# A change to a kernel

A Trainium2 kernel in Tile for eight cores. Each change is traced through the code before it is run; then its result is given, and at the end why.

## The inputs

From the reference program:

~~~python
kernel_name = 'mk_flamingo_gated_d1_seqx_r4_e34afb'
~~~

The reference program's inputs, by name, type and shape, before any split over the cores:

~~~text
x: bfloat16 [2, 1024, 256]
ctx_1024: bfloat16 [2, 77, 256]
g_xattn: bfloat16 [1]
g_ffn: bfloat16 [1]
L0_xattn_Wq: bfloat16 [256, 256]
L0_xattn_bq: bfloat16 [256]
L0_xattn_Wk: bfloat16 [256, 256]
L0_xattn_bk: bfloat16 [256]
L0_xattn_Wv: bfloat16 [256, 256]
L0_xattn_bv: bfloat16 [256]
L0_xattn_Wo: bfloat16 [256, 256]
L0_xattn_bo: bfloat16 [256]
L0_ffn_router_w: bfloat16 [8, 256]
L0_ffn_w1: bfloat16 [8, 256, 1024]
L0_ffn_b1: bfloat16 [8, 1024]
L0_ffn_w2: bfloat16 [8, 1024, 256]
L0_ffn_b2: bfloat16 [8, 256]
~~~

## The kernel

This version passes the check below.

~~~python
import numpy as np
import ml_dtypes
import concourse.tile as tile
from concourse import bass, mybir
from concourse.libnrt import (
    PhysicalAddress,
    get_dma_mask_from_physical,
    logical_to_physical_core_id,
)
F32 = mybir.dt.float32
BF16 = mybir.dt.bfloat16
ALU = mybir.AluOpType
ACT = mybir.ActivationFunctionType
AX = mybir.AxisListType
NK = 77
NKP = 80
NITER = 4
CAP = 384
SL = 64
GROUPS = [list(range(8))]
PIECES = ((0, 4), (4, 8), (8, 10))
def input_shard_spec():
    return {
        "x": ("core_a", ("core_b", "hbm"), None),
        "ctx_1024": ("core_a", None, None),
    }
def _consts():
    p = np.arange(128)
    c = np.arange(128)
    ca = np.concatenate(
        [np.eye(128), (p[:, None] // 16 == np.arange(8)[None, :])], axis=1
    ).astype(ml_dtypes.bfloat16)
    cb = np.concatenate(
        [
            -np.eye(128),
            (p[:, None] % 16 == np.arange(16)[None, :]),
            (p[:, None] <= c[None, :]),
            np.tile(-64.0 * np.arange(8)[None, :], (128, 1)),
            np.full((128, 8), SL + 0.5),
        ],
        axis=1,
    ).astype(ml_dtypes.bfloat16)
    iota = np.tile(np.arange(1, 513)[None, :], (128, 1)).astype(np.float16)
    cf = np.concatenate(
        [
            np.tile(np.arange(8)[None, :], (128, 1)),
            np.tile(64.0 * np.arange(8)[None, :], (128, 1)),
        ],
        axis=1,
    ).astype(np.float32)
    return ca, cb, iota, cf
def kernel(tc: tile.TileContext, ins: dict, outs: list) -> None:
    nc = tc.nc
    V, S, G, T, SP = nc.vector, nc.scalar, nc.gpsimd, nc.tensor, nc.sync
    ca_n, cb_n, iota_n, cf_n = _consts()
    cad = nc.inline_tensor(ca_n, name="ca_d")
    cbd = nc.inline_tensor(cb_n, name="cb_d")
    iod = nc.inline_tensor(iota_n, name="io_d")
    cfd = nc.inline_tensor(cf_n, name="cf_d")
    tabd = nc.inline_tensor(
        (np.arange(8)[None, :] < np.arange(8)[:, None]).astype(np.float32), name="ctab"
    )
    ins = {k: v[tuple(slice(None) for _ in v.shape)] for k, v in ins.items()}
    x_d, ctx_d = ins["x"], ins["ctx_1024"]
    out = outs[0][:, :, :]
    with (
        tc.sbuf_pool(name="sb", bufs=1) as sb,
        tc.psum_pool(name="ps", bufs=1) as pp,
    ):
        def bank(i, shape, dt=F32):
            return pp.tile(shape, dt, tag=f"b{i}", name=f"ps{i}")
        ca = sb.tile([128, 136], BF16, name="ca")
        cb = sb.tile([128, 288], BF16, name="cb")
        iota = sb.tile([128, 512], mybir.dt.float16, name="iota")
        cf = sb.tile([128, 16], F32, name="cf")
        ident, maskk = ca[:, 0:128], ca[:, 128:136]
        nident, ind16, tri, m64 = cb[:, 0:128], cb[:, 128:144], cb[:, 144:272], cb[:, 272:288]
        iota8, c64 = cf[:, 0:8], cf[:, 8:16]
        xt = sb.tile([128, 2, 256], BF16, name="xt")
        ct = sb.tile([128, 256], BF16, name="ct")
        wq = sb.tile([128, 2, 256], BF16, name="wq")
        wk = sb.tile([128, 2, 256], BF16, name="wk")
        wv = sb.tile([128, 2, 256], BF16, name="wv")
        wo = sb.tile([128, 2, 256], BF16, name="wo")
        rq = sb.tile([1, 256], BF16, name="rq")
        rk = sb.tile([1, 256], BF16, name="rk")
        rv = sb.tile([1, 256], BF16, name="rv")
        ro = sb.tile([1, 264], BF16, name="ro")
        rog = sb.tile([128, 264], BF16, name="rog")
        gt = sb.tile([128, 2], BF16, name="gt")
        sm_rows = sb.tile([98, 128], BF16, name="sm_rows")
        w1 = sb.tile([128, 8, 2, 1024], BF16, name="w1")
        w2 = sb.tile([128, 8, 8, 256], BF16, name="w2")
        msk = sb.tile([1, 8], F32, name="msk")
        ones = sb.tile([128, 256], BF16, name="ones")
        neg = sb.tile([128, 128], BF16, name="neg")
        nmean = sb.tile([128, 128], BF16, name="nmean")
        mhalf = sb.tile([128, 2], F32, name="mhalf")
        kblk = sb.tile([128, 2, NKP, 16], BF16, name="kblk")
        vblk = sb.tile([128, 2, NKP, 16], BF16, name="vblk")
        mskx = sb.tile([1, 8, 128], BF16, name="mskx")
        allr = [sb.tile([64, 7, 256], BF16, name=f"allr{i}") for i in range(4)]
        def half(name):
            return ins[name].rearrange("(k p) d -> p k d", p=128)
        G.memset(mhalf[:], -0.5)
        G.dma_start(
            sm_rows[0:16, :], ins["L0_ffn_router_w"].rearrange("e (k p) -> (e k) p", p=128)
        )
        G.dma_start(
            sm_rows[16:32, :], ins["L0_ffn_b2"].rearrange("e (k p) -> (e k) p", p=128)
        )
        SP.dma_start(xt[:], x_d[0].rearrange("(t p) d -> p t d", p=128))
        S.dma_start(ca[:], cad[:])
        SP.dma_start(ct[:NK, :], ctx_d[0])
        S.dma_start(wk[:], half("L0_xattn_Wk"))
        SP.dma_start(rk[:], ins["L0_xattn_bk"].unsqueeze(0))
        SP.dma_start(wq[:], half("L0_xattn_Wq"))
        SP.dma_start(rq[:], ins["L0_xattn_bq"].unsqueeze(0))
        SP.dma_start(wv[:], half("L0_xattn_Wv"))
        SP.dma_start(rv[:], ins["L0_xattn_bv"].unsqueeze(0))
        SP.dma_start(cb[:], cbd[:])
        SP.dma_start(wo[:], half("L0_xattn_Wo"))
        SP.dma_start(
            sm_rows[32:96, :], ins["L0_ffn_b1"].rearrange("e (t f) -> (e t) f", f=128)
        )
        SP.dma_start(
            sm_rows[96:98, :], ins["L0_xattn_bo"].rearrange("(k p) -> k p", p=128)
        )
        SP.dma_start(gt[:, 0:1], ins["g_xattn"].unsqueeze(0).to_broadcast([128, 1]))
        SP.dma_start(gt[:, 1:2], ins["g_ffn"].unsqueeze(0).to_broadcast([128, 1]))
        for e in range(8):
            SP.dma_start(
                w1[:, e], ins["L0_ffn_w1"][e].rearrange("(k p) f -> p k f", p=128)
            )
            SP.dma_start(
                w2[:, e], ins["L0_ffn_w2"][e].rearrange("(t p) d -> p t d", p=128)
            )
            if e == 0:
                SP.dma_start(ro[:, 0:256], ins["L0_xattn_bo"].unsqueeze(0))
                SP.dma_start(cf[:], cfd[:])
                SP.dma_start(iota[:], iod[:])
                pid = SP.partition_id()
                SP.dma_start(msk[:], tabd[bass.ds(pid, 1), :])
        def stats(nm):
            st = sb.tile([128, 2, 6], F32, name=nm + "st")
            mv = sb.tile([128, 2, 2], F32, name=nm + "mv")
            ve = sb.tile([128, 2], F32, name=nm + "ve")
            rs = sb.tile([128, 2], F32, name=nm + "rs")
            return st, mv, ve, rs
        st, mv, ve, rs = stats("ln1")
        st2, mv2, ve2, rs2 = stats("ln2")
        kT1 = sb.tile([128, NK], BF16, name="kT1")
        ctT = sb.tile([128, 2, NK], BF16, name="ctT")
        ksum = sb.tile([128, 2], F32, name="ksum")
        kbar = sb.tile([128, 2, 8], BF16, name="kbar")
        xn = sb.tile([128, 2, 256], BF16, name="xn")
        xnT = sb.tile([128, 2, 256], BF16, name="xnT")
        qT = sb.tile([128, 2, 256], BF16, name="qT")
        tg = sb.tile([128, 2], F32, name="tg")
        smx = sb.tile([128, 2, 16, 8], F32, name="smx")
        mb = sb.tile([128, 2, 16], F32, name="mb")
        s7 = sb.tile([128, 2, 16], F32, name="s7")
        mx = sb.tile([128, 2, 16], F32, name="mx")
        t0 = sb.tile([128, 2, 16], F32, name="t0")
        rc = sb.tile([128, 2, 16], F32, name="rc")
        dl = sb.tile([128, 2, 8, 16], BF16, name="dl")
        R = [[sb.tile([128, b - a, 128], BF16, name=f"r{t}{a}") for a, b in PIECES] for t in range(2)]
        M = [[sb.tile([128, b - a, 128], BF16, name=f"m{t}{a}") for a, b in PIECES] for t in range(2)]
        vT = sb.tile([128, 2, NK], BF16, name="vT")
        tT = sb.tile([128, 98], BF16, name="tT")
        b1T = tT[:, 32:96]
        rwT = tT[:, 0:16].rearrange("p (e k) -> p e k", k=2)
        b2T = tT[:, 16:32].rearrange("p (e k) -> p e k", k=2)
        rwc = sb.tile([128, 2, 8], BF16, name="rwc")
        woT = sb.tile([128, 2, 256], BF16, name="woT")
        wor = sb.tile([128, 2, 8], BF16, name="wor")
        sd = sb.tile([128, 2], F32, name="sd")
        lgx = sb.tile([128, 2, 8], F32, name="lgx")
        vw = sb.tile([128, 10, 264], BF16, name="vw")
        xc = sb.tile([128, 2, 256], BF16, name="xc")
        nmu = sb.tile([128, 2], F32, name="nmu")
        oh = sb.tile([128, 2, 8], BF16, name="oh")
        ls = sb.tile([128, 2, 8], F32, name="ls")
        m8 = sb.tile([128, 2, 8], F32, name="m8")
        ix = sb.tile([128, 2, 8], mybir.dt.uint32, name="ix")
        th = sb.tile([128, 2, 8], F32, name="th")
        lm = sb.tile([128, 2, 8], F32, name="lm")
        sd2 = sb.tile([128, 2], F32, name="sd2")
        gs = sb.tile([128, 2], F32, name="gs")
        dw = sb.tile([128, 2, 128], BF16, name="dw")
        flag = sb.tile([1, 1], mybir.dt.int32, name="flag")
        se = sb.tile([128, 2], F32, name="se")
        pr = sb.tile([128, 2], F32, name="pr")
        wt = sb.tile([128, 2], F32, name="wt")
        g1 = sb.tile([128, 2, 8], F32, name="g1")
        g2 = sb.tile([128, 2], F32, name="g2")
        PT = sb.tile([128, 4, 256], BF16, name="PT")
        yw = sb.tile([128, 4, 256], BF16, name="yw")
        res = [sb.tile([128, 256], BF16, name=f"res{t}") for t in range(2)]
        with tc.manual_schedule(
            engines={
                mybir.EngineType.PE,
                mybir.EngineType.DVE,
                mybir.EngineType.Activation,
                mybir.EngineType.Pool,
            }
        ):
            V.memset(ones[:], 1.0)
            V.memset(neg[:], -1.0 / 128)
            for blk in (kblk, vblk):
                V.memset(blk[:, 0, :, 8:16], 0.0)
                V.memset(blk[:, 1, :, 0:8], 0.0)
                V.memset(blk[:, 0, NK:, 0:8], 0.0)
                V.memset(blk[:, 1, NK:, 8:16], 0.0)
            V.memset(nmean[:], -1.0 / 256)
            V.memset(smx[:, :, :, 7:8], -1.0)
            pre = sb.tile([1, 1], F32, name="pre")
            S.activation(pre[:], ones[0:1, 0:1], ACT.Gelu)
            warm = bank(7, [128, 256])
            def dummy(n):
                for _ in range(n):
                    T.matmul(warm[:], ones[:, :128], ones[:], start=True, stop=True)
            dummy(11)
            for t in range(2):
                V.bn_stats(st[:, t, :], xt[:, t, :])
                V.bn_aggr(mv[:, t, :], st[:, t, :])
                V.tensor_scalar(ve[:, t : t + 1], mv[:, t, 1:2], 1e-5, None, ALU.add)
                G.tensor_tensor(
                    rs[:, t : t + 1], ve[:, t : t + 1], mhalf[:, t : t + 1], ALU.pow
                )
            ctp = bank(0, [128, 2, NKP], BF16)
            for k in range(2):
                T.transpose(
                    ctp[:, k, :NK], ct[:NK, k * 128 : (k + 1) * 128], ident[:NK, :NK]
                )
            S.copy(ctT[:], ctp[:, :, :NK])
            dummy(3)
            def proj_t(ps, w, r):
                for m in range(2):
                    for k in range(2):
                        T.matmul(
                            ps[:, m, :],
                            w[:, k, m * 128 : (m + 1) * 128],
                            ctT[:, k, :],
                            start=(m == 0 and k == 0),
                            stop=False,
                            skip_group_check=True,
                        )
                for m in range(2):
                    T.matmul(
                        ps[:, m, :],
                        r[:, m * 128 : (m + 1) * 128],
                        ones[0:1, :NK],
                        start=False,
                        stop=True,
                        skip_group_check=True,
                    )
            kps = bank(1, [128, 2, NK])
            proj_t(kps, wk, rk)
            S.copy(kT1[:], kps[:, 1, :])
            def normed(t):
                V.tensor_scalar(
                    xn[:, t, :],
                    xt[:, t, :],
                    mv[:, t, 0:1],
                    rs[:, t : t + 1],
                    ALU.subtract,
                    ALU.mult,
                )
            normed(0)
            V.tensor_tensor(
                kblk[:, 0, :NK, 0:8],
                kps[:, 0, :].unsqueeze(2).to_broadcast([128, NK, 8]),
                maskk.unsqueeze(1).to_broadcast([128, NK, 8]),
                ALU.mult,
            )
            G.tensor_tensor(
                kblk[:, 1, :NK, 8:16],
                kT1[:].unsqueeze(2).to_broadcast([128, NK, 8]),
                maskk.unsqueeze(1).to_broadcast([128, NK, 8]),
                ALU.mult,
            )
            normed(1)
            xtp = [bank(2, [128, 2, 128], BF16), bank(0, [128, 2, 128], BF16)]
            qps = [bank(3, [128, 2, 128]), bank(4, [128, 2, 128])]
            def flip_x(t):
                for k in range(2):
                    T.transpose(
                        xtp[t][:, k, :], xn[:, t, k * 128 : (k + 1) * 128], ident
                    )
                S.copy(xnT[:, :, t * 128 : (t + 1) * 128], xtp[t][:])
            dummy(1)
            flip_x(0)
            for t in range(2):
                for m in range(2):
                    T.matmul(
                        qps[t][:, m, :],
                        rq[:, m * 128 : (m + 1) * 128],
                        ones[0:1, :128],
                        start=(m == 0),
                        stop=False,
                        skip_group_check=True,
                    )
            def q_proj(t):
                for m in range(2):
                    for k in range(2):
                        T.matmul(
                            qps[t][:, m, :],
                            wq[:, k, m * 128 : (m + 1) * 128],
                            xnT[:, k, t * 128 : (t + 1) * 128],
                            start=False,
                            stop=(k == 1),
                            skip_group_check=True,
                        )
                S.activation(
                    qT[:, :, t * 128 : (t + 1) * 128], qps[t][:], ACT.Copy, scale=0.25
                )
            V.tensor_reduce(ksum[:], kps[:], AX.X, ALU.add)
            for m in range(2):
                V.tensor_scalar(
                    kbar[:, m, :], maskk, ksum[:, m : m + 1], 1.0 / NK, ALU.mult, ALU.mult
                )
            SPB = ((5, 6, 3, 1), (5, 3, 4, 5))
            PB = ((0, 1), (3, 4))
            both = []
            P = [[None] * 3, [None] * 3]
            spt = {}
            def score(t, j):
                sp_ = bank(SPB[t][j], [128, NK, 4])
                T.matmul(
                    sp_[:],
                    qT[:, j // 2, t * 128 : (t + 1) * 128],
                    kblk[:, j // 2, :NK, j * 4 : j * 4 + 4],
                    start=True,
                    stop=True,
                )
                spt[t, j] = sp_
            def red(t, j):
                V.tensor_reduce(
                    smx[:, t, j * 4 : j * 4 + 4, 0:7],
                    spt[t, j][:].rearrange("p (j g) h -> p h g j", g=7),
                    AX.X,
                    ALU.max,
                )
            def p_scores(t, pi):
                a, b = PIECES[pi]
                if pi == 2:
                    if not both:
                        both.append(bank(2, [128, 4, 128]))
                    pb = both[0][:, 2 * t : 2 * t + 2, :]
                else:
                    pb = bank(PB[t][pi], [128, 4, 128])
                for i in range(a, b):
                    for m in range(2):
                        T.matmul(
                            pb[:, i - a, :],
                            kblk[:, m, i * 8 : i * 8 + 8, :].rearrange("p k h -> p (k h)"),
                            qT[:, m, t * 128 : (t + 1) * 128],
                            start=(i == a and m == 0 and (t == 0 or pi != 2)),
                            stop=False,
                            skip_group_check=True,
                        )
                P[t][pi] = pb
            mpt = []
            kwb = []
            def keep_warm(n):
                if not kwb:
                    kwb.append(bank(7, [128, 256]))
                for _ in range(n):
                    T.matmul(kwb[0][:], ones[:, :128], ones[:], start=True, stop=True)
            def mean_scores():
                mps = bank(6, [128, 2, 16])
                for t in range(2):
                    for m in range(2):
                        T.matmul(
                            mps[:, t, m * 8 : (m + 1) * 8],
                            qT[:, m, t * 128 : (t + 1) * 128],
                            kbar[:, m, :],
                            start=(t == 0 and m == 0),
                            stop=True,
                            skip_group_check=True,
                        )
                mpt.append(mps)
            def mean_bound():
                V.tensor_scalar(mb[:], mpt[0][:], 1.0 / NK, None, ALU.subtract)
            def tail1(t):
                V.tensor_reduce(mx[:, t], smx[:, t, :, 0:7], AX.X, ALU.max)
                V.tensor_reduce(s7[:, t], smx[:, t], AX.X, ALU.add)
            def tail2(t):
                V.scalar_tensor_tensor(
                    t0[:, t], mx[:, t], 1.0, mb[:, t], ALU.subtract, ALU.max
                )
            def NT(t):
                V.scalar_tensor_tensor(
                    dl[:, t],
                    s7[:, t].unsqueeze(1).to_broadcast([128, 8, 16]),
                    1.0 / 7,
                    t0[:, t].unsqueeze(1).to_broadcast([128, 8, 16]),
                    ALU.mult,
                    ALU.max,
                )
            def U(t, pieces=(0, 2, 1)):
                for pi in pieces:
                    a, b = PIECES[pi]
                    for i in range(a, b):
                        T.matmul(
                            P[t][pi][:, i - a, :],
                            dl[:, t].rearrange("p k h -> p (k h)"),
                            nident,
                            start=False,
                            stop=True,
                            skip_group_check=True,
                        )
            def RA(t):
                for pi in range(2):
                    S.activation(R[t][pi][:], P[t][pi][:], ACT.Relu)
            def R2(t):
                V.tensor_scalar(R[t][2][:], P[t][2][:], 0.0, None, ALU.max)
            def MK(t, pi):
                V.tensor_scalar(M[t][pi][:], R[t][pi][:], 0.0, None, ALU.is_gt)
            smb = []
            def SUM(t, w, pieces):
                if not smb:
                    smb.append(bank(6, [128, 2, 16]))
                    smb.append(bank(5, [128, 2, 16]))
                dst = smb[t][:, w, :]
                if w == 0 and 0 in pieces:
                    T.matmul(
                        dst, neg[:], ones[:, :16], start=True, stop=False, skip_group_check=True
                    )
                for pi in pieces:
                    a, b = PIECES[pi]
                    for i in range(a, b):
                        kk = 80 if i == 9 else 128
                        T.matmul(
                            dst,
                            (R, M)[w][t][pi][:kk, i - a, :],
                            ind16[:kk],
                            start=False,
                            stop=(i == 7),
                            skip_group_check=True,
                        )
            def RC(t):
                V.reciprocal(rc[:, t], smb[t][:, 1, :])
            def DL(t):
                V.scalar_tensor_tensor(
                    dl[:, t],
                    rc[:, t].unsqueeze(1).to_broadcast([128, 8, 16]),
                    1.0,
                    smb[t][:, 0, :].unsqueeze(1).to_broadcast([128, 8, 16]),
                    ALU.min,
                    ALU.mult,
                )
            vpt = []
            def v_proj():
                vps = bank(7, [128, 2, NK])
                proj_t(vps, wv, rv)
                vpt.append(vps)
            def v_copy():
                S.copy(vT[:], vpt[0][:])
                for m in range(2):
                    G.tensor_tensor(
                        vblk[:, m, :NK, m * 8 : m * 8 + 8],
                        vT[:, m, :].unsqueeze(2).to_broadcast([128, NK, 8]),
                        maskk.unsqueeze(1).to_broadcast([128, NK, 8]),
                        ALU.mult,
                    )
                G.tensor_tensor(sd[:], ve[:], rs[:], ALU.mult)
                G.memset(rog[:], 0.0)
                for i in range(4):
                    G.memset(allr[i][:], 0.0)
                G.tensor_copy(
                    mskx[:], msk[:].unsqueeze(2).to_broadcast([1, 8, 128])
                )
            def small_rows():
                tps = bank(7, [128, 98], BF16)
                T.transpose(tps[:], sm_rows[:], ident[:98, :98])
                S.copy(tT[:], tps[:])
            def center():
                rps = bank(7, [128, 2, 8])
                for k in range(2):
                    T.matmul(rps[:, k, :], ident, rwT[:, :, k], start=True, stop=False)
                    T.matmul(rps[:, k, :], nmean[:], rwT[:, :, 0], start=False, stop=False)
                    T.matmul(rps[:, k, :], nmean[:], rwT[:, :, 1], start=False, stop=True)
                S.copy(rwc[:], rps[:])
            def wo_t():
                wtp = bank(7, [128, 2, 256], BF16)
                for k in range(2):
                    for m in range(2):
                        T.transpose(
                            wtp[:, k, m * 128 : (m + 1) * 128],
                            wo[:, m, k * 128 : (k + 1) * 128],
                            ident,
                        )
                S.copy(woT[:], wtp[:])
            def router_rows():
                wrp = bank(7, [128, 5, 8])
                for m in range(2):
                    for k in range(2):
                        T.matmul(
                            wrp[:, m, :],
                            woT[:, k, m * 128 : (m + 1) * 128],
                            rwc[:, k, :],
                            start=(m == 0 and k == 0),
                            stop=(k == 1),
                            skip_group_check=True,
                        )
                for t in range(2):
                    for k in range(2):
                        T.matmul(
                            wrp[:, 2 + t, :],
                            xnT[:, k, t * 128 : (t + 1) * 128],
                            rwc[:, k, :],
                            start=False,
                            stop=(k == 1),
                            skip_group_check=True,
                        )
                for k in range(2):
                    T.matmul(
                        wrp[0:1, 4, :],
                        tT[:, 96 + k : 97 + k],
                        rwc[:, k, :],
                        start=False,
                        stop=(k == 1),
                        skip_group_check=True,
                    )
                S.copy(wor[:], wrp[:, 0:2, :])
                S.copy(ro[:, 256:264], wrp[0:1, 4, :])
                for t in range(2):
                    S.activation(
                        lgx[:, t, :], wrp[:, 2 + t, :], ACT.Copy, scale=sd[:, t : t + 1]
                    )
            vwp = {}
            def vw_mm(i):
                if i % 2 == 0:
                    vwp[i] = bank(7, [128, 2, 256])
                for m in range(2):
                    T.matmul(
                        vwp[i - i % 2][:, i % 2, :],
                        vblk[:, m, i * 8 : i * 8 + 8, :].rearrange("p k h -> p (k h)"),
                        wo[:, m, :],
                        start=(m == 0),
                        stop=(m == 1),
                    )
            def vw_cp(i):
                S.activation(
                    vw[:, i : i + 2, 0:256], vwp[i][:], ACT.Copy, scale=tg[:, 0:1]
                )
            def vw_router():
                wps = bank(7, [128, 10, 8])
                for i in range(10):
                    for m in range(2):
                        T.matmul(
                            wps[:, i, :],
                            vblk[:, m, i * 8 : i * 8 + 8, :].rearrange("p k h -> p (k h)"),
                            wor[:, m, :],
                            start=(i == 0 and m == 0),
                            stop=(m == 1),
                            skip_group_check=True,
                        )
                S.activation(vw[:, :, 256:264], wps[:], ACT.Copy, scale=tg[:, 0:1])
                G.tensor_scalar(rog[0:1, :], ro[:], tg[0:1, 0:1], None, ALU.mult)
            q_proj(0)
            v_proj()
            v_copy()
            flip_x(1)
            score(0, 0)
            score(0, 1)
            q_proj(1)
            score(0, 2)
            red(0, 0)
            score(0, 3)
            red(0, 1)
            p_scores(0, 0)
            red(0, 2)
            mean_scores()
            p_scores(0, 2)
            score(1, 0)
            score(1, 1)
            score(1, 2)
            red(0, 3)
            mean_bound()
            S.activation(tg[:], gt[:], ACT.Tanh)
            tail1(0)
            tail2(0)
            p_scores(0, 1)
            small_rows()
            NT(0)
            U(0)
            S.activation(R[0][0][:], P[0][0][:], ACT.Relu)
            center()
            S.activation(R[0][1][:], P[0][1][:], ACT.Relu)
            red(1, 0)
            red(1, 1)
            score(1, 3)
            R2(0)
            wo_t()
            p_scores(1, 0)
            red(1, 2)
            MK(0, 0)
            MK(0, 2)
            p_scores(1, 2)
            red(1, 3)
            p_scores(1, 1)
            MK(0, 1)
            router_rows()
            tail1(1)
            SUM(0, 0, (0, 2, 1))
            SUM(0, 1, (0, 2, 1))
            vw_mm(0)
            vw_mm(1)
            vw_cp(0)
            tail2(1)
            NT(1)
            U(1)
            RA(1)
            RC(0)
            DL(0)
            R2(1)
            extra = [
                lambda: (vw_mm(2), vw_mm(3), vw_cp(2)),
                lambda: (vw_mm(4), vw_mm(5), vw_cp(4)),
                lambda: vw_mm(6),
                lambda: (vw_mm(7), vw_cp(6)),
                lambda: (vw_mm(8), vw_mm(9), vw_cp(8)),
                vw_router,
                lambda: (attn_pre(0), attn_pre(1)),
            ]
            x1p = [None, None]
            def attn_pre(t):
                x1p[t] = bank(7 * (1 - t), [128, 264])
                T.matmul(
                    x1p[t][:],
                    ones[:, :128],
                    rog[:],
                    start=True,
                    stop=False,
                    skip_group_check=True,
                )
                T.matmul(
                    x1p[t][:, 0:256],
                    ident,
                    xt[:, t, :],
                    start=False,
                    stop=False,
                    skip_group_check=True,
                )
            done = [1, 0]
            t = 0
            while done[1] < NITER:
                for pi in (0, 2, 1):
                    MK(1 - t, pi)
                U(t, (0, 2))
                if done == [1, 0]:
                    SUM(1, 0, (0, 2))
                SUM(1 - t, 1, (0, 2))
                SUM(1 - t, 0, (1,))
                SUM(1 - t, 1, (1,))
                U(t, (1,))
                RA(t)
                R2(t)
                RC(1 - t)
                DL(1 - t)
                done[1 - t] += 1
                extra.pop(0)()
                if done[t] < NITER:
                    SUM(t, 0, (0, 2))
                t = 1 - t
            U(1)
            RA(1)
            R2(1)
            def attn(t, keys=(0, 1, 2, 3, 8, 9, 4, 5, 6, 7)):
                if True:
                    for i in keys:
                        pi = 2 if i > 7 else i // 4
                        a = PIECES[pi][0]
                        kk = 80 if i == 9 else 128
                        T.matmul(
                            x1p[t][:],
                            R[t][pi][:kk, i - a, :],
                            vw[:kk, i, :],
                            start=False,
                            stop=(i == 7),
                            skip_group_check=True,
                        )
            posps = bank(1, [128, 3, 16])
            kw2 = bank(2, [128, 256])
            q2 = sb.tile([128, 2, 8], F32, name="q2")
            q3 = sb.tile([128, 2, 8], F32, name="q3")
            ds = sb.tile([128, 2], F32, name="ds")
            Pm = sb.tile([128, 2, 512], BF16, name="Pm")
            def warm2(n):
                for _ in range(n):
                    T.matmul(kw2[:], ones[:, :128], ones[:], start=True, stop=True)
            def lg(t):
                V.tensor_tensor(ls[:, t, :], x1p[t][:, 256:264], lgx[:, t, :], ALU.add)
            def bn(t):
                V.bn_stats(st2[:, t, :], x1p[t][:, 0:256])
            def aggr(t):
                V.bn_aggr(mv2[:, t, :], st2[:, t, :])
            def var(t):
                V.tensor_scalar(ve2[:, t : t + 1], mv2[:, t, 1:2], 1e-5, None, ALU.add)
                G.tensor_tensor(
                    rs2[:, t : t + 1], ve2[:, t : t + 1], mhalf[:, t : t + 1], ALU.pow
                )
            def centered(t):
                V.tensor_scalar(nmu[:, t : t + 1], mv2[:, t, 0:1], -1.0, None, ALU.mult)
                S.activation(
                    xc[:, t, :], x1p[t][:, 0:256], ACT.Identity, bias=nmu[:, t : t + 1]
                )
            def mxi(t):
                V.max_index(ix[:, t, :], m8[:, t, :], ls[:, t, :])
            def onehot(t):
                V.tensor_tensor(
                    oh[:, t, :], iota8, ix[:, t, 0:1].to_broadcast([128, 8]), ALU.is_equal
                )
            def pos(t):
                T.matmul(
                    posps[:, t, :], neg[:], m64, start=(t == 0), stop=False, skip_group_check=True
                )
                for w in range(2):
                    dst = posps[:, t, w * 8 : w * 8 + 8]
                    if t == 1:
                        T.matmul(
                            dst, ones[:, :128], oh[:, 0, :], start=False, stop=False, skip_group_check=True
                        )
                    T.matmul(dst, tri, oh[:, t, :], start=False, stop=True, skip_group_check=True)
            def place_a(t):
                V.scalar_tensor_tensor(
                    q2[:, t, :], posps[:, t, 8:16], 0.0, oh[:, t, :], ALU.is_le, ALU.mult
                )
            def place_b(t):
                V.scalar_tensor_tensor(
                    q3[:, t, :],
                    posps[:, t, 0:8],
                    1.0,
                    q2[:, t, :],
                    ALU.mult,
                    ALU.mult,
                    accum_out=ds[:, t : t + 1],
                )
            def onehot_slots(t):
                V.tensor_scalar(
                    Pm[:, t, :],
                    iota[:],
                    ds[:, t : t + 1],
                    rs2[:, t : t + 1],
                    ALU.is_equal,
                    ALU.mult,
                )
            CUT = ((0, 128), (128, 512))
            xp = [
                [bank(3, [128, 128]), bank(4, [128, 128])],
                [bank(5, [128, 384]), bank(6, [128, 384])],
            ]
            def dispatch(t, c):
                a, b = CUT[c]
                for k in range(2):
                    T.matmul(
                        xp[c][k][:],
                        xc[:, t, k * 128 : (k + 1) * 128],
                        Pm[:, t, a:b],
                        start=(t == 0),
                        stop=(t == 1),
                        skip_group_check=True,
                    )
            def collect(c):
                V.tensor_copy(xe[c][:, 0], xp[c][0][:])
                S.copy(xe[c][:, 1], xp[c][1][:])
            def below_max(t):
                V.tensor_scalar(
                    lm[:, t, :], ls[:, t, :], m8[:, t, 0:1], 0.5, ALU.subtract, ALU.mult
                )
            def half_tanh(t):
                S.activation(
                    th[:, t, :], lm[:, t, :], ACT.Tanh, scale=rs2[:, t : t + 1]
                )
            def prob_a():
                V.tensor_scalar(th[:], th[:], -1.0, 1.0, ALU.mult, ALU.add)
            def prob_b():
                V.reciprocal(th[:], th[:])
            def prob_c():
                V.tensor_reduce(se[:], th[:], AX.X, ALU.add)
            def prob_d():
                V.tensor_scalar(se[:], se[:], 2.0, -8.0, ALU.mult, ALU.add)
            def prob_e():
                V.reciprocal(pr[:], se[:])
                G.tensor_tensor(pr[:], pr[:], sd2[:], ALU.mult)
            def where(t):
                V.scalar_tensor_tensor(
                    q3[:, t, :],
                    posps[:, t, 0:8],
                    1.0,
                    oh[:, t, :],
                    ALU.mult,
                    ALU.mult,
                    accum_out=gs[:, t : t + 1],
                )
            cntp = posps[0:1, 2, 0:8]
            cnt = sb.tile([1, 8], BF16, name="cnt")
            xe = [
                sb.tile([128, 2, 128], BF16, name="xe0"),
                sb.tile([128, 2, 384], BF16, name="xe1"),
            ]
            attn(0)
            lg(0)
            V.max(m8[:, 0, :], ls[:, 0, :])
            bn(0)
            mxi(0)
            aggr(0)
            onehot(0)
            var(0)
            centered(0)
            attn(1, (0, 1, 2, 3, 8, 9, 4, 5))
            pos(0)
            attn(1, (6, 7))
            warm2(9)
            bn(1)
            lg(1)
            place_a(0)
            aggr(1)
            V.max(m8[:, 1, :], ls[:, 1, :])
            var(1)
            mxi(1)
            place_b(0)
            onehot(1)
            onehot_slots(0)
            G.tensor_tensor(sd2[:], ve2[:], rs2[:], ALU.mult)
            pos(1)
            dispatch(0, 0)
            dispatch(0, 1)
            place_a(1)
            centered(1)
            place_b(1)
            T.matmul(cntp, ones[:, 0:1], oh[:, 0, :], start=False, stop=False, skip_group_check=True)
            T.matmul(cntp, ones[:, 0:1], oh[:, 1, :], start=False, stop=True, skip_group_check=True)
            S.copy(cnt[:], cntp)
            onehot_slots(1)
            below_max(0)
            below_max(1)
            half_tanh(0)
            half_tanh(1)
            warm2(2)
            dispatch(1, 0)
            dispatch(1, 1)
            V.tensor_reduce(flag[:], cnt[:], AX.X, ALU.max)
            collect(0)
            collect(1)
            where(0)
            where(1)
            prob_a()
            warm2(1)
            prob_b()
            most = nc.values_load(
                flag[0:1, 0:1],
                engines=[
                    mybir.EngineType.PE,
                    mybir.EngineType.DVE,
                    mybir.EngineType.Activation,
                ],
                min_val=0,
                max_val=256,
                skip_runtime_bounds_check_because="a count of this core's 256 tokens",
            )
        every = sb.tile([1, 8, 8], BF16, name="every")
        with tc.collective(replica_groups=GROUPS, shared_outs=[every[:]], sems=1) as cc:
            (recv,) = cc.sems
            inc = cc.remote_dma_broadcast_einops(
                every[:], cnt[:], remote_sem=recv, repeat="R p f -> S p R f"
            )
            cc.wait_inc(recv, inc, acquire=[every[:]])
        def offsets():
            offp = bank(6, [128, 8])
            T.matmul(offp[:], ones[0:1, :128], m64[0:1, 0:8], start=True, stop=False)
            for r in range(8):
                T.matmul(
                    offp[:], mskx[:, r, :], every[:, r, :], start=False, stop=(r == 7)
                )
            return offp
        def weight(offp):
            for t in range(2):
                V.scalar_tensor_tensor(
                    g1[:, t, :],
                    offp[:],
                    gs[:, t : t + 1],
                    oh[:, t, :],
                    ALU.add,
                    ALU.mult,
                    accum_out=g2[:, t : t + 1],
                )
            G.tensor_scalar(g2[:], g2[:], CAP + 0.5, tg[:, 1:2], ALU.is_lt, ALU.mult)
            G.tensor_tensor(wt[:], g2[:], pr[:], ALU.mult)
            for t in range(2):
                G.tensor_scalar(
                    dw[:, t, :], ident, wt[:, t : t + 1], None, ALU.mult
                )
        def transpose_slots(h):
            ptp = bank(5, [128, 2, 256])
            for q in range(2):
                for t in range(2):
                    T.matmul(
                        ptp[:, q, t * 128 : (t + 1) * 128],
                        Pm[:, t, (2 * h + q) * 128 : (2 * h + q + 1) * 128],
                        dw[:, t, :],
                        start=(q == 0 and t == 0),
                        stop=True,
                        skip_group_check=True,
                    )
            S.copy(PT[:, 2 * h : 2 * h + 2, :], ptp[:])
        hps, hgs, yps, ybs = {}, {}, {}, {}
        def layer1(e):
            hp = bank((2, 1, 5, 2, 1, 2, 1, 2)[e], [128, 8, SL])
            src, o = (xe[0], e * SL) if e < 2 else (xe[1], e * SL - 128)
            for f in range(8):
                for k in range(2):
                    T.matmul(
                        hp[:, f, :],
                        w1[:, e, k, f * 128 : (f + 1) * 128],
                        src[:, k, o : o + SL],
                        start=(k == 0),
                        stop=(k == 1),
                    )
            hps[e] = hp
        def act1(e):
            hb = sb.tile([128, 8, SL], BF16, name=f"hb{e % 4}", bufs=1)
            V.tensor_tensor(
                hb[:],
                hps[e][:],
                b1T[:, e * 8 : (e + 1) * 8].unsqueeze(2).to_broadcast([128, 8, SL]),
                ALU.add,
            )
            hg = sb.tile([128, 8, SL], BF16, name=f"hg{e % 4}", bufs=1)
            S.activation(hg[:], hb[:], ACT.Gelu)
            hgs[e] = hg
        def layer2(e):
            q, u = e // 2, e % 2
            for dh in range(2):
                if u == 0:
                    yps[q, dh] = bank(3 + dh, [128, 2, SL])
                for f in range(8):
                    T.matmul(
                        yps[q, dh][:, u, :],
                        w2[:, e, f, dh * 128 : (dh + 1) * 128],
                        hgs[e][:, f, :],
                        start=(f == 0),
                        stop=(f == 7),
                    )
        def bias2(q):
            for dh in range(2):
                yb = sb.tile([128, 2, SL], BF16, name=f"yb{dh}", bufs=2)
                V.tensor_tensor(
                    yb[:],
                    yps[q, dh][:],
                    b2T[:, 2 * q : 2 * q + 2, dh].unsqueeze(2).to_broadcast([128, 2, SL]),
                    ALU.add,
                )
                ybs[q, dh] = yb
        def flip(q):
            yt = bank(6, [128, 2, 128], BF16)
            for dh in range(2):
                T.transpose(yt[:, dh, :], ybs[q, dh][:].rearrange("p u s -> p (u s)"), ident)
            S.copy(yw[:, q, :], yt[:])
        def flip_half(q, dh, yt):
            T.transpose(yt[:], ybs[q, dh][:].rearrange("p u s -> p (u s)"), ident)
            S.copy(yw[:, q, dh * 128 : (dh + 1) * 128], yt[:])
        def combine(q, a=0, b=256, last=False):
            for t in range(2):
                T.matmul(
                    x1p[t][:, a:b],
                    PT[:, q, t * 128 : (t + 1) * 128],
                    yw[:, q, a:b],
                    start=False,
                    stop=last,
                    skip_group_check=True,
                )
        with tc.manual_schedule(
            engines={
                mybir.EngineType.PE,
                mybir.EngineType.DVE,
                mybir.EngineType.Activation,
                mybir.EngineType.Pool,
            }
        ):
            layer1(0)
            act1(0)
            prob_c()
            layer1(1)
            act1(1)
            prob_d()
            layer1(2)
            offp = offsets()
            act1(2)
            prob_e()
            weight(offp)
            layer1(3)
            act1(3)
            layer2(0)
            layer2(1)
            bias2(0)
            layer1(4)
            flip(0)
            act1(4)
            layer2(2)
            layer1(5)
            act1(5)
            layer2(3)
            bias2(1)
            layer1(6)
            transpose_slots(0)
            act1(6)
            layer2(4)
            flip(1)
            layer1(7)
            act1(7)
            layer2(5)
            bias2(2)
            transpose_slots(1)
            combine(0)
            layer2(6)
            flip(2)
            combine(1)
            layer2(7)
            bias2(3)
            combine(2)
            yt = [bank(i, [128, 128], BF16) for i in (6, 1)]
        def tail():
            flip_half(3, 0, yt[0])
            flip_half(3, 1, yt[1])
            combine(3, 0, 128)
            combine(3, 128, 256, last=True)
            V.tensor_copy(res[0][:], x1p[0][:, 0:256])
            S.copy(res[1][:], x1p[1][:, 0:256])
        def rest():
            hx = sb.tile([128, 2, 256], BF16, name="hx")
            hxT = sb.tile([128, 2, 256], BF16, name="hxT")
            acc = sb.tile([128, 2, 256], F32, name="acc")
            accb = sb.tile([128, 2, 256], BF16, name="accb")
            ov8 = sb.tile([128, 2, 8], F32, name="ov8")
            wr = sb.tile([128, 2], F32, name="wr")
            V.tensor_tensor(ov8[:], oh[:], q2[:], ALU.subtract)
            V.tensor_tensor(wr[:], wt[:], rs2[:], ALU.mult)
            V.memset(acc[:], 0.0)
            for t in range(2):
                V.tensor_scalar(hx[:, t], xc[:, t], rs2[:, t : t + 1], None, ALU.mult)
            hxp = bank(3, [128, 2, 256], BF16)
            for t in range(2):
                for k in range(2):
                    T.transpose(
                        hxp[:, k, t * 128 : (t + 1) * 128],
                        hx[:, t, k * 128 : (k + 1) * 128],
                        ident,
                    )
            V.tensor_copy(hxT[:], hxp[:])
            for e in range(8):
                hb = sb.tile([128, 8, 256], BF16, name="hbr", bufs=1)
                hg = sb.tile([128, 8, 256], BF16, name="hgr", bufs=1)
                bd = sb.tile([128, 2, 128], BF16, name="bdr", bufs=1)
                for c in range(4):
                    hp = bank((2, 5)[c % 2], [128, 2, 256])
                    for f in range(2):
                        for k in range(2):
                            T.matmul(
                                hp[:, f, :],
                                w1[:, e, k, (2 * c + f) * 128 : (2 * c + f + 1) * 128],
                                hxT[:, k, :],
                                start=(k == 0),
                                stop=(k == 1),
                            )
                    V.tensor_tensor(
                        hb[:, 2 * c : 2 * c + 2],
                        hp[:],
                        b1T[:, e * 8 + 2 * c : e * 8 + 2 * c + 2]
                        .unsqueeze(2)
                        .to_broadcast([128, 2, 256]),
                        ALU.add,
                    )
                    S.activation(hg[:, 2 * c : 2 * c + 2], hb[:, 2 * c : 2 * c + 2], ACT.Gelu)
                for dh in range(2):
                    V.tensor_tensor(
                        bd[:, dh],
                        ident,
                        b2T[:, e, dh : dh + 1].to_broadcast([128, 128]),
                        ALU.mult,
                    )
                for t in range(2):
                    yp = bank(3 + t, [128, 256])
                    T.matmul(
                        yp[:],
                        ones[:, :128],
                        bd[:].rearrange("p k d -> p (k d)"),
                        start=True,
                        stop=False,
                    )
                    for f in range(8):
                        T.matmul(
                            yp[:],
                            hg[:, f, t * 128 : (t + 1) * 128],
                            w2[:, e, f, :],
                            start=False,
                            stop=(f == 7),
                        )
                    V.scalar_tensor_tensor(
                        acc[:, t], yp[:], ov8[:, t, e : e + 1], acc[:, t], ALU.mult, ALU.add
                    )
            for t in range(2):
                V.tensor_scalar(accb[:, t], acc[:, t], wr[:, t : t + 1], None, ALU.mult)
                T.matmul(
                    x1p[t][:, 0:256],
                    ident,
                    accb[:, t],
                    start=False,
                    stop=True,
                    skip_group_check=True,
                )
        with tc.manual_schedule(
            engines={
                mybir.EngineType.PE,
                mybir.EngineType.DVE,
                mybir.EngineType.Activation,
            }
        ):
            with tc.If(most > SL, preferred_fallthrough_block=False) as cmp:
                rest()
                tail()
            with cmp.Else():
                tail()
        ov = out.rearrange("b (c t h p) d -> (t h) p (b c) d", t=2, h=2, p=64)
        with tc.collective(
            replica_groups=GROUPS, shared_outs=[a[:] for a in allr], sems=4
        ) as cc:
            recv = list(cc.sems)
            def piece(i):
                return res[i // 2][(i % 2) * 64 : (i % 2) * 64 + 64, :]
            def arms(act):
                for arm in tc.SwitchCoreId([mybir.EngineType.Pool], n=512):
                    r = arm.logical % 8
                    root = logical_to_physical_core_id(arm.logical - r, arm.node_id_4)
                    act(arm, r, root)
            def wait(arm, root, i):
                total = 0
                for k in range(1, 8):
                    ph = logical_to_physical_core_id(arm.logical + k, arm.node_id_4)
                    total += bin(get_dma_mask_from_physical(ph, root)).count("1")
                cc.wait_inc(recv[i], total, acquire=[allr[i][:]])
            def first(arm, r, root):
                if r == 0:
                    cc.wait_entry_barrier(synchronizes=[])
                    wait(arm, root, 0)
                    return
                rp = PhysicalAddress.from_phys(root)
                for i in range(4):
                    cc.remote_dma(
                        allr[i][:, r - 1],
                        piece(i),
                        remote_sem=recv[i],
                        pid=rp.pnc,
                        routing_id=rp.rid,
                        dma_engine_mask=get_dma_mask_from_physical(arm.pa.phys, root),
                    )
            def later(i):
                def act(arm, r, root):
                    if r == 0:
                        wait(arm, root, i)
                    else:
                        G.engine_nop()
                return act
            for t in range(2):
                SP.dma_start(
                    out.rearrange("b (c t p) d -> t p (b c) d", t=2, p=128)[t][:, 0], res[t][:]
                )
            arms(first)
            S.dma_start(ov[0][:, 1:8], allr[0][:])
            for i in range(1, 4):
                arms(later(i))
                (SP, S)[i % 2 == 0].dma_start(ov[i][:, 1:8], allr[i][:])
~~~

## The check

Each version is built for the chip and then run in the instruction-level simulator with its race detector on. The run must end, and the outputs must be finite and agree with the reference within bounds. A version can fail by a data race, a semaphore race, a deadlock, NaN or inf, wrong values, a read of memory that it has not written, or a refusal by the build. The simulator fills memory that was never written with NaN and refuses most reads of bytes that still belong to an earlier tile. Tile gives a tile its slot at its first write; tiles of one tag take their slots in the order in which the code first writes them, while other ready work may be reordered; a deadlock over slots is found when the kernel is built.

## Change 1, to the kernel above

~~~diff
--- before.py
+++ after.py
@@ -594,8 +594,8 @@
             red(1, 1)
             score(1, 3)
             R2(0)
+            p_scores(1, 0)
             wo_t()
-            p_scores(1, 0)
             red(1, 2)
             MK(0, 0)
             MK(0, 2)
@@ -607,28 +607,28 @@
             tail1(1)
             SUM(0, 0, (0, 2, 1))
             SUM(0, 1, (0, 2, 1))
-            vw_mm(0)
-            vw_mm(1)
-            vw_cp(0)
             tail2(1)
             NT(1)
             U(1)
+            vw_mm(0)
+            vw_mm(1)
             RA(1)
             RC(0)
             DL(0)
             R2(1)
+            vw_cp(0)
             extra = [
-                lambda: (vw_mm(2), vw_mm(3), vw_cp(2)),
-                lambda: (vw_mm(4), vw_mm(5), vw_cp(4)),
+                lambda: vw_mm(4),
+                lambda: (vw_mm(5), vw_cp(4)),
                 lambda: vw_mm(6),
                 lambda: (vw_mm(7), vw_cp(6)),
                 lambda: (vw_mm(8), vw_mm(9), vw_cp(8)),
-                vw_router,
-                lambda: (attn_pre(0), attn_pre(1)),
+                lambda: (vw_router(), attn_pre(0)),
+                lambda: attn_pre(1),
             ]
             x1p = [None, None]
             def attn_pre(t):
-                x1p[t] = bank(7 * (1 - t), [128, 264])
+                x1p[t] = bank(6 * (1 - t), [128, 264])
                 T.matmul(
                     x1p[t][:],
                     ones[:, :128],
@@ -666,9 +666,6 @@
                 if done[t] < NITER:
                     SUM(t, 0, (0, 2))
                 t = 1 - t
-            U(1)
-            RA(1)
-            R2(1)
             def attn(t, keys=(0, 1, 2, 3, 8, 9, 4, 5, 6, 7)):
                 if True:
                     for i in keys:
@@ -683,6 +680,10 @@
                             stop=(i == 7),
                             skip_group_check=True,
                         )
+            attn(0, (0, 1, 2, 3))
+            U(1)
+            RA(1)
+            R2(1)
             posps = bank(1, [128, 3, 16])
             kw2 = bank(2, [128, 256])
             q2 = sb.tile([128, 2, 8], F32, name="q2")
@@ -751,7 +752,7 @@
             CUT = ((0, 128), (128, 512))
             xp = [
                 [bank(3, [128, 128]), bank(4, [128, 128])],
-                [bank(5, [128, 384]), bank(6, [128, 384])],
+                [bank(5, [128, 384]), bank(7, [128, 384])],
             ]
             def dispatch(t, c):
                 a, b = CUT[c]
@@ -802,7 +803,7 @@
                 sb.tile([128, 2, 128], BF16, name="xe0"),
                 sb.tile([128, 2, 384], BF16, name="xe1"),
             ]
-            attn(0)
+            attn(0, (8, 9, 4, 5, 6, 7))
             lg(0)
             V.max(m8[:, 0, :], ls[:, 0, :])
             bn(0)
@@ -870,7 +871,7 @@
             )
             cc.wait_inc(recv, inc, acquire=[every[:]])
         def offsets():
-            offp = bank(6, [128, 8])
+            offp = bank(7, [128, 8])
             T.matmul(offp[:], ones[0:1, :128], m64[0:1, 0:8], start=True, stop=False)
             for r in range(8):
                 T.matmul(
@@ -956,7 +957,7 @@
                 )
                 ybs[q, dh] = yb
         def flip(q):
-            yt = bank(6, [128, 2, 128], BF16)
+            yt = bank(7, [128, 2, 128], BF16)
             for dh in range(2):
                 T.transpose(yt[:, dh, :], ybs[q, dh][:].rearrange("p u s -> p (u s)"), ident)
             S.copy(yw[:, q, :], yt[:])
@@ -1022,7 +1023,7 @@
             layer2(7)
             bias2(3)
             combine(2)
-            yt = [bank(i, [128, 128], BF16) for i in (6, 1)]
+            yt = [bank(i, [128, 128], BF16) for i in (7, 1)]
         def tail():
             flip_half(3, 0, yt[0])
             flip_half(3, 1, yt[1])
~~~

### Trace

1. Hunks in diff order.
 - `p_scores(1, 0)` moves ahead of `wo_t()`; tags b3 and b7.
 - `vw_mm(0)`, `vw_mm(1)` move behind `U(1)` and `vw_cp(0)` behind `R2(1)`; tag b7, tile `vw`.
 - `extra` is rewritten, still seven entries; tag b7, `vw`, `rog`.
 - `attn_pre` takes `bank(6 * (1 - t), ...)`, so `x1p[0]` goes from b7 to b6; `x1p[1]` stays on b0.
 - `attn(0, (0, 1, 2, 3))` now comes before the final `U(1)`, `RA(1)`, `R2(1)`; the later call becomes `attn(0, (8, 9, 4, 5, 6, 7))`.
 - `xp[1][1]`, `offp`, the `yt` of `flip` and the first tail `yt` go from b6 to b7.

2. `p_scores(1, 0)` earlier. `PB[1][0]` is 3. The previous b3 tile is `score(1, 1)`, since `SPB[1]` is (5, 3, 4, 5). Its reader is `red(1, 1)`, already issued on the Vector engine before `score(1, 3)`. Does the earlier placement make PE wait on something behind it? `red(1, 1)` needs only `score(1, 1)`, earlier on PE, and the `R2(0)` that follows needs only `U(0)`. The operands `kblk` and `qT` are long complete. `red(1, 2)` frees b4, which is needed by `p_scores(1, 1)`, still later. No cycle arises.

3. `vw_mm(0)` behind `U(1)`. The b7 tile before it is `wrp` from `router_rows`, whose readers are Scalar copies and activations issued before. On Scalar the new order is `RA(1)`, then `vw_cp(0)`. `RA(1)` needs `U(1)`, which PE issues before `vw_mm(0)`; `U(1)` needs `NT(1)` on the Vector engine, in front of it. The next b7 tile, `vwp[4]`, comes in the first loop trip and is first written after `vw_cp(0)` reads `vwp[0]`. This wait points backwards, so there is no deadlock.

4. The loop and the count of `extra`. Start: `done = [1, 0]`, t = 0.
 - Trip 1 (t = 0): `done[1]` = 1, pop 0 is `vw_mm(4)`.
 - Trip 2 (t = 1): `done[0]` = 2, pop 1 is `vw_mm(5)`, `vw_cp(4)`.
 - Trip 3: `done[1]` = 2, `vw_mm(6)`.
 - Trip 4: `done[0]` = 3, `vw_mm(7)`, `vw_cp(6)`.
 - Trip 5: `done[1]` = 3, `vw_mm(8)`, `vw_mm(9)`, `vw_cp(8)`.
 - Trip 6 (t = 1): `done[0]` = 4, `vw_router()`, `attn_pre(0)`.
 - Trip 7 (t = 0): `done[1]` = 4, `attn_pre(1)`; the loop ends.
 Seven pops and seven entries agree.
 `vw_mm(5)` uses `vwp[i - i % 2]`, which is `vwp[4]`, made in trip 1, so the key exists. `vw_mm(7)` likewise finds `vwp[6]`.

5. Is every slice of `vw` still written? The writers are `vw_cp(i)`, which fills `vw[:, i : i + 2, 0:256]`, and `vw_router`, which fills `vw[:, :, 256:264]`. The calls of `vw_cp` after the change are `vw_cp(0)`, `vw_cp(4)`, `vw_cp(6)` and `vw_cp(8)`. They fill indices 0, 1, 4, 5, 6, 7, 8, 9. The old first entry was `lambda: (vw_mm(2), vw_mm(3), vw_cp(2))`; the hunk deletes it, and no added line calls `vw_mm(2)`, `vw_mm(3)` or `vw_cp(2)`. Between `R2(1)` and the `while` there are only `extra`, `x1p` and `attn_pre`. Thus `vw[:, 2:4, 0:256]` has no writer anywhere: 2 × 256 BF16 values in each of 128 partitions. `vw` comes from `sb.tile([128, 10, 264], BF16, name="vw")`, and no memset touches it.

6. Who reads these bytes? `attn(0, (0, 1, 2, 3))` runs `T.matmul(x1p[t][:], R[t][pi][:kk, i - a, :], vw[:kk, i, :], ...)`. For i = 2, kk is 128 and `vw[:128, 2, :]` is the moving operand with 264 columns, of which 0:256 were never written. i = 3 does the same. `attn(1, (0, 1, 2, 3, 8, 9, 4, 5))` reads them again. No branch encloses these calls, and every core takes them. The simulator holds NaN in those bytes. A zero in `R` does not mask it, because zero times NaN is NaN, so all of `x1p[0][:, 0:256]` would become NaN, then `st2`, `rs2` and the output. The finding is certain on every schedule: no later instruction could be pulled ahead to write the bytes, since none exists.

7. Bank 6 for `x1p[0]`. The tile before it is `smb[0]`. In trip 6, `RC(0)` and `DL(0)` read it before the pop; `SUM(t, 0, (0, 2))` at the end of that trip has t = 1, hence `smb[1]` on b5. Trip 7 sums only side 1 (1 - t = 1), and `done[0]` is 4, so its last `SUM` is skipped. `smb[0]` is dead when `attn_pre(0)` first writes b6. The question of an overlapped accumulator is closed by `if done[t] < NITER`.

8. Bank 0 for `x1p[1]`: the tile before is `P[0][0]`, last read by `RA(0)` in trip 7, ahead of the pop. `attn_pre(0)` reads `rog`; `vw_router` ends with `G.tensor_scalar(rog[0:1, :], ...)` in the same entry, in front of it. Both are sound.

9. Early `attn(0, (0, 1, 2, 3))`. `R[0][0]` is written by `RA(0)` of trip 7; nothing rewrites it afterwards, because the closing `RA(1)` and `R2(1)` touch side 1. The group on b6 was opened by `start=True` in `attn_pre(0)` and the later matmuls use `start=False`. The Trainium skill's PSUM page says that a `first_mm` matmul clears the bits of the whole bank on the quadrants it writes; the interposed `U(1)` writes `P[1]` on b3, b4 and the shared b2 with `start=False`, so the partial sum on b6 keeps its bits.

10. Bank 7 afterwards. The order of first writes is `wps`, `xp[1][1]`, `offp`, the `flip` tiles, then the tail `yt`. `wps` is read by the Scalar activation in `vw_router`; `xp[1][1]` by `S.copy(xe[c][:, 1], ...)` in `collect(1)`; `offp` by `weight(offp)` before `flip(0)`; each `flip` tile by its `S.copy`. `x1p[0]` lives on b6 to the end, and no remaining `bank(6, ...)` call comes after it: `rest()` uses 2, 3, 4 and 5. The exchange of banks 6 and 7 is complete.

11. Weighing. The bank moves and reorderings hold. The dropped `vw_cp(2)` leaves `vw[:, 2:4, 0:256]` unwritten, and the first read is the matmul for key block 2 in `attn(0, (0, 1, 2, 3))`, on every core and schedule. The forecast is a read of memory never written. The same event seen one instruction later would be NaN in `x1p[0]`, which is the rival label; the read comes first. The rewrite looks like a rebalancing of `extra` that lost an entry, not a timing stub.

Verdict before the run: it reads memory that it has not written, or goes out of bounds (chance of passing: 2 in 100).

### Result

The version read memory that it had not written, or went out of bounds.

~~~text
concourse.bass_interp.WorkerFailure: Worker process crashed during simulation: 1 (exit code 1), 2 (exit code 1), 3 (exit code 1), 4 (exit code 1), 5 (exit code 1), 6 (exit code 1), 7 (exit code 1), 8 (exit code 1)
Worker 1 raised RuntimeError: Attempt to read data for sbuf tensor vw_213 (id: 79) accessed memory that's partially uninitialized
(The other workers' errors are in this exception's `raised`, and on stderr.)
~~~

## Trying a fix

Step 5 already found this fault. The message's `vw_213` is the tile `vw`; "partially uninitialized" fits its missing indices 2 and 3, columns 0:256. Restoring `vw_mm(2)`, `vw_mm(3)` and `vw_cp(2)` before `vw_mm(4)` keeps seven entries of `extra`.

~~~diff
--- before.py
+++ after.py
@@ -619,5 +619,5 @@
             vw_cp(0)
             extra = [
-                lambda: vw_mm(4),
+                lambda: (vw_mm(2), vw_mm(3), vw_cp(2), vw_mm(4)),
                 lambda: (vw_mm(5), vw_cp(4)),
                 lambda: vw_mm(6),
~~~

With `vw_cp` called for 0, 2, 4, 6 and 8, all ten blocks of `vw` are written before `attn(0, (0, 1, 2, 3))`. Bank 7 gains a tile between `vwp[0]` and `vwp[4]`; its waits on `vw_cp(0)` and `vw_cp(2)` both point backwards, so no cycle appears. Seven pops still meet seven entries. The remaining risk is a fault in the exchange of banks 6 and 7 that the early stop hid, which seems small. Chance of passing: 94 in 100.

The patched version passed the check.

The run confirms that `vw` now has a writer for every block read, and that the exchange of banks 6 and 7 passes the check in the simulator; the patched version was not run on a chip. The patch cures the fault. It gives up `vw_mm(4)` as the sole call of its entry: on PE it now waits for `vw_cp(2)`. By the code, the three calls could also stand right after `vw_cp(0)`; that version was not run.

## Why change 1 failed

The rule comes from the check and the message: most reads of bytes never written are refused, this matmul's read of `vw` among them. Before the change, the first entry of `extra` protected these lines.

The output on a chip would be harmed: by the code, value blocks 2 and 3 would be whatever SBUF held, weighted by `R` into `x1p` and the output. Not run on a chip.

The trace in hindsight. The forecast was right. Step 5 decided it, by listing the `vw_cp` calls and finding indices 2 and 3 absent; step 6 followed the gap to `attn`.

One sentence of step 5 is inexact: between `R2(1)` and the `while` the changed code also has `vw_cp(0)`, `done` and `t`. Step 5 lists `vw_cp(0)` among the writers, and none of the three writes blocks 2 and 3, so the finding stands.

The result settles that uninitialized `vw` is refused, not reported later as NaN. It does not by itself settle steps 7 to 10: the failing version was built, so no deadlock over slots was found, but its run stopped at a read of `vw`, before any output was compared. The patched version keeps the exchange of banks 6 and 7 and the early `attn`, and it passed the check, which supports those steps in the simulator only. The trace named no second fault, and the patched run showed none.

To carry over. When a change redistributes a list of deferred calls that fill slices of one tile, list the slices each remaining writer covers and compare them with the slices read. An unchanged entry count does not show that every slice is still written.
